# A change to a kernel

A Trainium2 kernel in raw Bass. Each change is traced through the code before it is run; then its result is given, and at the end why.

## The inputs

From the reference program:

~~~python
kernel_name = 'mk_adaln_d2_jaxref_r8_111f4b'
~~~

The reference program's inputs, by name, type and shape:

~~~text
L0_attn_x: float32 [8, 512, 128]
L0_attn_w_qkv: float32 [128, 384]
L0_attn_b_qkv: float32 [384]
L0_attn_w_proj: float32 [128, 128]
L0_attn_b_proj: float32 [128]
L0_ffn_W1: float32 [8, 256, 128]
L0_ffn_b1: float32 [8, 256]
L0_ffn_W2: float32 [8, 128, 256]
L0_ffn_b2: float32 [8, 128]
L0_ffn_Wg: float32 [8, 128]
L0_ffn_bg: float32 [8]
L0_c: float32 [8, 128]
L0_wmod: float32 [128, 768]
L1_attn_Wq: float32 [128, 768]
L1_attn_Wk: float32 [128, 768]
L1_attn_Wv: float32 [128, 1536]
L1_attn_Wg: float32 [128, 1536]
L1_attn_Wo: float32 [1536, 128]
L1_attn_conv_q: float32 [768, 4]
L1_attn_conv_k: float32 [768, 4]
L1_attn_conv_v: float32 [1536, 4]
L1_attn_Wgk: float32 [128, 12]
L1_attn_Wb: float32 [128, 12]
L1_attn_b_b: float32 [12]
L1_attn_A_log: float32 [12]
L1_attn_dt_bias: float32 [12]
L1_attn_g_norm_weight: float32 [128]
L1_ffn_router_w: float32 [128, 8]
L1_ffn_w1: float32 [128, 512]
L1_ffn_b1: float32 [512]
L1_ffn_w2: float32 [512, 128]
L1_ffn_b2: float32 [128]
L1_c: float32 [8, 128]
L1_wmod: float32 [128, 768]
~~~

## The kernel

This version passes the check below. Parts that the changes do not touch are left out, as marked.

~~~python
from contextlib import ExitStack
import concourse.bass as bass
from concourse import mybir
F32 = mybir.dt.float32
BF16 = mybir.dt.bfloat16
U32 = mybir.dt.uint32
ALU = mybir.AluOpType
ACT = mybir.ActivationFunctionType
AX = mybir.AxisListType
P = 128
MASKED = -1.0e30
ENTER, LEAVE = (0, 3), 4
# ... lines 13 to 19 stand in the diff
    "top_d": 1, "top_e": 1, "comb_ready": 1, "ct_ps": 1, "ct_sb": 1, "b2_ps": 1, "hid_ps": 16, "hid_sb": 16,
    "moe_ps": 8, "moe_acc": 8, "gb_ps": 1, "gb_z": 1, "gb_e": 1, "gk_ready": 1, "z_ps": 24, "tap0": 24, "taps": 24, "taps_added": 24,
# ... lines 22 to 28 stand in the diff
    "wo_done": 4, "rt_ps": 1, "rt_d": 1, "rt_e": 1, "rt_ready": 1, "f_ps": 4, "f_sb": 4, "f2_ps": 1,
}
def at(b, signal, k, ahead=0):
    return b * IN_ROW[signal.name] + ahead * IN_ROW[signal.name] + k
def wide(ap, shape):
    return ap.unsqueeze(len(ap.shape)).to_broadcast(shape)
def adaln_two_layers(nc, L0_attn_x, L0_attn_w_qkv, L0_attn_b_qkv, L0_attn_w_proj, L0_attn_b_proj, L0_ffn_W1, L0_ffn_b1,
                     L0_ffn_W2, L0_ffn_b2, L0_ffn_Wg, L0_ffn_bg, L0_c, L0_wmod, L1_attn_Wq, L1_attn_Wk, L1_attn_Wv,
                     L1_attn_Wg, L1_attn_Wo, L1_attn_conv_q, L1_attn_conv_k, L1_attn_conv_v, L1_attn_Wgk, L1_attn_Wb,
                     L1_attn_b_b, L1_attn_A_log, L1_attn_dt_bias, L1_attn_g_norm_weight, L1_ffn_router_w, L1_ffn_w1,
                     L1_ffn_b1, L1_ffn_w2, L1_ffn_b2, L1_c, L1_wmod, out):
    NB, T, D = L0_attn_x.shape
    NT = T // P
    HA, DA = 16, 8
    SA = DA ** -0.5
    PARTS = 3
# ... lines 45 to 47 left out
    HD, DK, DV = 12, 64, 128
    NP = HD // 2
    NG, GH = 3, 4
    NL, LH = 2, 6
    L_16, L_SB, L_PS = 3 * NL, 5 * NL, 8 * NL
    HS = [slice(0, 8, 2), slice(1, 8, 2), slice(8, 12)]
    BEFORE = [2, 2, 3]
# ... lines 55 to 61 left out
    with ExitStack() as ctx:
# ... lines 63 to 67 left out
        PS = [banks[:, 512 * i:512 * (i + 1)] for i in range(8)]
        def sig(name):
            return ctx.enter_context(nc.semaphore(name))
# ... lines 71 to 77 left out
        mask_q = sb("mask_q", [P, GH, P], BF16)
        mask_k = sb("mask_k", [P, GH, P], BF16)
# ... lines 80 to 140 left out
        pt = pt_a.rearrange("p (i h w) -> p i h w", i=2, h=HD)
# ... lines 142 to 145 left out
        rb, qse, dl, ob = heads(rb_a), heads(qse_a), heads(dl_a), heads(ob_a)
# ... lines 147 to 164 left out
        beta = sb("beta", [P, NT, HD])
        dec = sb("dec", [P, NT, 2, HD])
        neg_dec = sb("neg_dec", [P, NT, HD])
        dec_end = sb("dec_end", [P, NT, NP])
        ssq = sb("ssq", [P, NT, 2 * HD])
# ... lines 170 to 214 left out
        x_in, w_in, wc_in, gates_in = sig("x_in"), sig("w_in"), sig("wc_in"), sig("gates_in")
        v_pads = sig("v_pads")
        b2_gated, bp_gated, x_biased, lg_go = sig("b2_gated"), sig("bp_gated"), sig("x_biased"), sig("lg_go")
        xin_free, x_done, out_sent = sig("xin_free"), sig("x_done"), sig("out_sent")
        ln_var, ln_rstd, ln_xn, ln_ps, h_ready = [sig(n) for n in ("ln_var", "ln_rstd", "ln_xn", "ln_ps", "h_ready")]
        dve_step, act_step = sig("dve_step"), sig("act_step")
        qk_ps, qk_f, qk_parts, rest_made, v_ps, v_ready = [sig(n) for n in (
            "qk_ps", "qk_f", "qk_parts", "rest_made", "v_ps", "v_ready")]
        stacks_in = [sig("stacks_in_low"), sig("stacks_in_high")]
        parts_out = [sig("parts_out_q"), sig("parts_out_k")]
        s_ps, s_max, m_parts, m_ps, m_sb, m_out = [sig(n) for n in (
            "s_ps", "s_max", "m_parts", "m_ps", "m_sb", "m_out")]
        m_in = [sig("m_in_0"), sig("m_in_1")]
        st_ps, p_ready, pv_ps, y_sb, yt_ps, y_norm, y2_ps, y2_sb, proj_ps = [sig(n) for n in (
            "st_ps", "p_ready", "pv_ps", "y_sb", "yt_ps", "y_norm", "y2_ps", "y2_sb", "proj_ps")]
        lg_ps, top_d, top_e, comb_ready, ct_ps, ct_sb, b2_ps, hid_ps, hid_sb, moe_ps, moe_acc = [sig(n) for n in (
            "lg_ps", "top_d", "top_e", "comb_ready", "ct_ps", "ct_sb", "b2_ps", "hid_ps", "hid_sb", "moe_ps", "moe_acc")]
        gb_ps, gb_z, gb_e, gk_ready = [sig(n) for n in ("gb_ps", "gb_z", "gb_e", "gk_ready")]
        z_ps, tap0, taps, taps_added, qkv_t, vt_ps, v_tok = [sig(n) for n in (
            "z_ps", "tap0", "taps", "taps_added", "qkv_t", "vt_ps", "v_tok")]
        gm_ready, small_ps, kt_ps, qt_ps, dec_ready, k_sq, q_sq = [sig(n) for n in (
            "gm_ready", "small_ps", "kt_ps", "qt_ps", "dec_ready", "k_sq", "q_sq")]
        k_ss, q_ss, k_norm, q_norm, beta_ready, v_scaled, kd_ready = [sig(n) for n in (
            "k_ss", "q_ss", "k_norm", "q_norm", "beta_ready", "v_scaled", "kd_ready")]
# ... lines 239 to 244 stand in the diff
            "ks_ps", "r_ready", "qs_ps", "qse_ready", "yd_ps", "dl_ready", "pd_ps", "o_ready", "su_ps", "sd_ready", "s_ready")]
        gt_ps, gate_ready, osq_ready, ot_ready, of_ready, on_ready, og_ready, og_ps, ogt_ready, wo_ps, wo_done = [
            sig(n) for n in ("gt_ps", "gate_ready", "osq_ready", "ot_ready", "of_ready", "on_ready", "og_ready", "og_ps",
                             "ogt_ready", "wo_ps", "wo_done")]
        rt_ps, rt_d, rt_e, rt_ready, f_ps, f_sb, f2_ps = [sig(n) for n in (
            "rt_ps", "rt_d", "rt_e", "rt_ready", "f_ps", "f_sb", "f2_ps")]
        ln_bank = PS[0]
        qk_banks, v_bank = PS[0:2], PS[2]
        y2_bank, proj_bank = PS[4], PS[5]
        max_banks, y_bank, yt_bank = [PS[0], PS[7]], PS[5], PS[7]
        HALF = [(t, range(h, h + n)) for t, n in enumerate((8, 4, 2, 2)) for h in range(0, HG, n)]
        NU = len(HALF)
        UNITS = [(t, range(hs.start + HG * i, hs.stop + HG * i)) for i in range(2) for t, hs in HALF]
        def unit_banks(u):
            return [(1, 3), (3, 5)][u % 2] if u < NU else [(3, 5), (6, 8)][(u - NU) % 2]
        def unit_scores(u):
            t, hs = UNITS[u]
            a, z = unit_banks(u)
            per_bank = len(hs) // 2
# ... lines 264 to 289 left out
        low_banks, high_banks, ks_banks, su_banks = PS[0:3], PS[3:6], PS[5:8], PS[6:8]
# ... lines 291 to 301 left out
        for c in range(NT):
# ... lines 303 to 309 left out
            elif c:
# ... lines 311 to 391 left out
        def _(pe):
# ... lines 393 to 396 left out
            for i, (l, j) in enumerate([(l, j) for l in range(2) for j in (0, 1, 3, 4)]):
# ... lines 398 to 405 left out
            def transpose_norm(b, k):
                pe.wait_ge(ln_xn, at(b, ln_xn, k + 1))
                for t in range(NT):
                    last = tr(ln_bank[:, t * P:(t + 1) * P], xn[:, t, :], ident[:, :])
                last.then_inc(ln_ps, 1)
            def enter_norm(b, ahead):
                transpose_norm(b, ENTER[ahead])
            def enter_qkv(b, ahead):
                pe.wait_ge(h_ready, at(b, h_ready, ENTER[ahead] + 1))
# ... lines 415 to 421 left out
            def scores(b, ahead, u):
                t, hs = UNITS[u]
# ... lines 424 to 426 left out
                elif u == NU:
                    pe.wait_ge(stacks_in[1], at(b, stacks_in[1], 32, ahead))
                    pe.wait_ge(s_max, at(b, s_max, NU - 1, ahead))
                elif u != 1 and u != NU + 1:
                    pe.wait_ge(s_max, at(b, s_max, u - 1, ahead))
                e = (t + 1) * P
                per_bank = len(hs) // 2
                for i in range(2):
                    ps = PS[unit_banks(u)[0] + i][:, 0:per_bank * e].rearrange("p (h w) -> p h w", h=per_bank)
                    for j in range(per_bank):
                        h = hs[per_bank * i + j]
# ... lines 438 to 455 left out
            with pe.Fori(0, NB) as b:
                lowers = [0]
                def layer_norm(k):
# ... lines 459 to 462 left out
                    pe.wait_ge(h_ready, at(b, h_ready, k + 1))
# ... lines 464 to 469 left out
                def scores_t(h):
                    if h % HG == 0:
                        pe.wait_ge(m_in[h // HG], at(b, m_in[h // HG], 16))
                    for i, lot in enumerate(([0], [1], [2, 3])):
# ... lines 474 to 476 left out
                        elif h == HG:
                            pe.wait_ge(s_max, at(b, s_max, 2 * NU))
                        elif h:
# ... lines 480 to 599 left out
                def to_tokens(n):
# ... lines 601 to 605 left out
                    elif i >= 2:
# ... lines 607 to 610 left out
                def decays():
                    pe.wait_ge(gk_ready, at(b, gk_ready, 1))
                    steps_of = gk[:, :, :].rearrange("p c h -> p (c h)")
                    for k, mask in enumerate((upto, later, ones)):
# ... lines 615 to 617 left out
                def convolve(i):
                    tiles = lots(pe_stops)[i]
                    if i == 3:
                        pe.wait_ge(dt_ready, at(b, dt_ready, 2 * NG))
                    for n in range(tiles.start + (Z_LEAD if i else 0), min(tiles.stop + Z_LEAD, NCV)):
                        if n == Z_LEAD:
                            decays()
                        elif n == 2 * Z_LEAD:
# ... lines 626 to 639 left out
                def to_rows(c, first, done, banks):
                    for i, lot in enumerate((range(0, 4), range(4, NP))):
# ... lines 642 to 646 left out
                def keys(c):
                    if c == 0:
                        pe.wait_ge(qkv_t, at(b, qkv_t, NQK))
                    elif c == 1:
                        pe.wait_ge(pt_ready, at(b, pt_ready, NG))
# ... lines 652 to 655 left out
                    elif c > 2:
# ... lines 657 to 659 left out
                def queries(c):
                    if c == 1:
                        pe.wait_ge(pt_ready, at(b, pt_ready, NG))
                        keep_warm(5, 22)
                    to_rows(c, 0, qt_ps, q_banks(c))
                def mask(c):
                    pe.wait_ge(gm_ready, at(b, gm_ready, c + 1))
                    for g in range(NG):
                        if c == 0 and g == 0:
                            pe.wait_ge(dec_ready, at(b, dec_ready, 1))
                        elif c == 1 and g == 0:
                            pe.wait_ge(q_sq, at(b, q_sq, 2 * (c + 1)))
                        ps = l_banks(c)[g]
                        mm(ps[:, :], later[:, :], gm[:, GH * g:GH * (g + 1), :].rearrange("p h w -> p (h w)"), start=True, stop=False)
                        mm(ps[:, :], ident_bf[:, :], mask_k[:, :, :].rearrange("p h w -> p (h w)"), start=False, stop=True).then_inc(l_ps, 1)
                def key_row(g, j):
                    h = range(HD)[HS[g]][j]
                    return h, slice(DK * (h % 2), DK * (h % 2) + DK)
                def key_products(c, banks, with_first, done, ready):
                    sl = slice(c * P, (c + 1) * P)
                    for n, (g, j) in enumerate(BY_ROWS):
# ... lines 681 to 691 left out
                def gram(c):
                    if c == 0:
                        n = pe_stops[0] + Z_LEAD
                        pe.wait_ge(taps, at(b, taps, n - 2))
                        keep_warm(2 + n % 3, 20)
                    if c < 2:
                        pe.wait_ge(dt_ready, at(b, dt_ready, NG * (c + 1)))
                    else:
                        pe.wait_ge(o_ready, at(b, o_ready, NG * (c - 1)))
                    if c > 2:
                        pe.wait_ge(wo_done, at(b, wo_done, c - 2))
                    key_products(c, g_banks(c), NP, g_ps, lambda g: None)
                def attend(c):
                    def multiplied(g):
                        if c < 2:
                            pe.wait_ge(gd_ready, at(b, gd_ready, NG * c + g + 1))
                    key_products(c, qk2_banks(c), 0, qk2_ps, multiplied)
# ... lines 709 to 715 stand in the diff
                        pe.wait_ge(gd_ready, at(b, gd_ready, NG * (c + 2)))
                        pe.wait_ge(pt_ready, at(b, pt_ready, NG * (c + 2)))
                    else:
                        pe.wait_ge(o_ready, at(b, o_ready, NG * c))
                        pe.wait_ge(wo_done, at(b, wo_done, c - 1))
                    for s in range(8):
                        keep_warm(3, {3: 4, 4: 2, 6: 2}.get(s, 0))
                        for g in range(NL):
                            if s == 1:
                                pe.wait_ge(lv_16, at(b, lv_16, n16 + g + 1))
                            elif s == 3:
                                pe.wait_ge(lv_16, at(b, lv_16, n16 + 2 * NL + g + 1))
                            elif s == 4:
                                pe.wait_ge(lv_sb, at(b, lv_sb, nsb + g + 1))
                            elif s == 6:
                                pe.wait_ge(lv_sb, at(b, lv_sb, nsb + NL + g + 1))
                            elif s == 7:
# ... lines 733 to 736 left out
                            for j in range(LH):
# ... lines 738 to 745 left out
                                for q in (0, DK) if s != 4 else (0,):
                                    r = slice(q, q + DK)
                                    up, low = slice(q, q + 32), slice(q + 32, q + DK)
                                    if s == 0:
                                        out_at, lhs, rhs = ps[r, o:o + DK], bms[c % 2][r, h, r], t16[r, h, :]
                                    elif s == 1:
                                        out_at, lhs, rhs = ps[r, o:o + DK], ub[r, h, :], x16[r, h, :]
                                    elif s == 2:
                                        out_at, lhs, rhs = ps[r, o:o + DK], x16[r, h, :], ub[r, h, :]
                                    elif s == 3:
                                        out_at, lhs, rhs = ps[low, o:o + 32], bms[c % 2][up, h, low], tw[up, h, 0:32]
                                    elif s == 4:
# ... lines 758 to 761 left out
                            last.then_inc(lv_ps, 1)
                def gate_proj(c):
                    for g in range(NG):
                        if c + 2 < NT and g == 2:
                            pe.wait_ge(gd_ready, at(b, gd_ready, NG * (c + 3)))
                        elif c + 2 == NT and g == 2:
                            pe.wait_ge(o_ready, at(b, o_ready, NG * (c + 1)))
                        elif c + 1 == NT and g == 0:
                            pe.wait_ge(wo_done, at(b, wo_done, c - 1))
                        elif c + 1 == NT and g == 1:
# ... lines 772 to 774 left out
                def scan(c):
                    sl = slice(c * P, (c + 1) * P)
                    pe.wait_ge(s_ready, at(b, s_ready, 2 * c + 1))
                    if c + 1 == NT:
                        pe.wait_ge(h_ready, at(b, h_ready, ENTER[1] + 1))
# ... lines 780 to 784 left out
                    for name, done, banks in (("ks", ks_ps, ks_banks), ("qs", qs_ps, low_banks)):
                        if name == "qs" and c + 2 < NT:
                            pe.wait_ge(q_sq, at(b, q_sq, 2 * (c + 3)))
                            pe.wait_ge(dt_ready, at(b, dt_ready, NG * (c + 3)))
                        elif name == "qs" and c + 1 == NT:
                            pe.wait_ge(qk_f, at(b, qk_f, 2, 1))
                            pe.wait_ge(v_ready, at(b, v_ready, 1, 1))
                        for n, (g, j) in enumerate(BY_ROWS):
# ... lines 793 to 801 left out
                    for g in range(NG):
                        if g == 0 and c + 2 < NT:
                            pe.wait_ge(lv_sb, at(b, lv_sb, L_SB * (c + 1)))
                        if g == 0 and c == 0:
                            pe.wait_ge(x_zero, at(b, x_zero, 1))
                        pe.wait_ge(r_ready, at(b, r_ready, NG * c + g + 1))
                        ps = high_banks[g]
                        for j, h in enumerate(range(HD)[HS[g]]):
                            last = mm(ps[:, j * P:(j + 1) * P], xw[:, h, :], rb[:, h, :], start=True, stop=True)
                        last.then_inc(yd_ps, 1)
                    if c + 1 < NT:
                        pe.wait_ge(kd_ready, at(b, kd_ready, c + 1))
                        for i, lot in enumerate((range(0, 4), range(4, NP))):
                            pe.wait_ge(dl_ready, at(b, dl_ready, NG * c + (2 if i == 0 else 3)))
                            ps = su_banks[i]
                            for n in lot:
                                for s in range(2):
                                    last = mm(ps[DK * s:DK * (s + 1), n % 4 * DV:(n % 4 + 1) * DV], kd[:, c % 2, 2 * n + s, :],
                                              dl[:, 2 * n + s, :], start=True, stop=True)
                            last.then_inc(su_ps, 1)
                    for g in range(NG):
                        if c + 1 == NT:
                            pe.wait_ge(dl_ready, at(b, dl_ready, NG * c + g + 1))
                        pe.wait_ge(qse_ready, at(b, qse_ready, NG * c + g + 1))
                        ps = low_banks[g]
                        for j, h in enumerate(range(HD)[HS[g]]):
                            last = mm(ps[:, j * P:(j + 1) * P], pt[:, c % 2, h, :], dl[:, h, :], start=True, stop=True)
                        last.then_inc(pd_ps, 1)
                def project(c):
# ... lines 831 to 834 left out
                    for g in range(NG):
# ... lines 836 to 840 left out
                        for j in range(GH):
                            last = tr(ps[:, j * P:(j + 1) * P], og[:, GH * g + j, :], ident[:, :])
# ... lines 843 to 881 left out
        def _(dve):
            V = nc.vector
            pro = [0]
            def then(ins):
                pro[0] += 1
                ins.then_inc(dve_pro, 1)
# ... lines 888 to 917 left out
            def step():
                steps[0] += 1
                return at(row[0], dve_step, steps[0])
            def statistics(b, k, src):
# ... lines 922 to 932 left out
                V.tensor_tensor(mv[:, 1, :], mv[:, 1, :], mv[:, 2, :], ALU.add).then_inc(ln_var, 1)
            def normalise(b, k, src):
                dve.wait_ge(ln_rstd, at(b, ln_rstd, k + 1))
                for t in range(NT):
                    last = V.tensor_scalar(xn[:, t, :], src[:, t, :], mv[:, 0, t:t + 1], rstd[:, t:t + 1], ALU.subtract, ALU.mult)
                last.then_inc(ln_xn, 1)
            def modulate(b, k, dst, mod):
                dve.wait_ge(ln_ps, at(b, ln_ps, k + 1))
                V.tensor_scalar(dst, ln_bank[:, :], mod[:, 1:2], mod[:, 0:1], ALU.mult, ALU.add).then_inc(h_ready, 1)
# ... lines 942 to 954 left out
            def row_max(b, ahead, u):
                t, hs = UNITS[u]
                dve.wait_ge(s_ps, at(b, s_ps, u + 1, ahead))
                dst = mx[:, hs.start:hs.stop, t].rearrange("p (i h) -> p i h", i=2)
# ... lines 959 to 979 left out
            with dve.Fori(0, NB) as b:
# ... lines 981 to 994 left out
                for g in range(4):
# ... lines 996 to 999 left out
                    V.tensor_tensor(y_tok[:, :, 32 * g:32 * (g + 1)].rearrange("p c (h d) -> p c h d", d=DA), ps[:, :, :, 0:DA],
                                    wide(rec[:, :, :], [P, NT, 4, DA]), ALU.mult).then_inc(y_norm, 1)
# ... lines 1002 to 1079 left out
                V.reciprocal(beta[:, :, :], zb).then_inc(gk_ready, 1)
                def convolve(i):
                    for n in lots(tap_stops)[i]:
                        dve.wait_ge(tap0, at(b, tap0, n + 1))
                        ps, a = z_bank(n), acc[:, n % 4, :]
                        for k in (2, 3):
                            ins = V.scalar_tensor_tensor(a[:, k:T], ps[:, 0:T - k], conv[:, n, 3 - k:4 - k], a[:, k:T], ALU.mult, ALU.add)
                            if k < 3:
                                ins.then_inc(dve_step, 1)
                                dve.wait_ge(dve_step, step())
                        ins.then_inc(taps, 1)
                def keys(c):
                    dve.wait_ge(k_sq, at(b, k_sq, 2 * c + 2))
                    V.reduce_sum(ssq[:, c, HD:2 * HD], ksq.rearrange("p (h d) -> p h d", d=DK), AX.X).then_inc(k_ss, 1)
                def queries(c):
                    dve.wait_ge(q_sq, at(b, q_sq, 2 * c + 2))
                    V.reduce_sum(ssq[:, c, 0:HD], qsq.rearrange("p (h d) -> p h d", d=DK), AX.X).then_inc(q_ss, 1)
                def key_scale(c):
                    if c == 0:
# ... lines 1099 to 1110 stand in the diff
                        V.tensor_tensor(bms[c % 2][:, hs, :], g_banks(c)[g][:, :].rearrange("p (h t) -> p h t", h=GH), dt[:, hs, :], ALU.mult).then_inc(gd_ready, 1)
                def attend(c):
                    for g, hs in enumerate(HS):
                        dve.wait_ge(qk2_ps, at(b, qk2_ps, NG * c + g + 1))
                        V.tensor_tensor(pt[:, c % 2, hs, :], qk2_banks(c)[g][:, :].rearrange("p (h t) -> p h t", h=GH), dt[:, hs, :], ALU.mult).then_inc(pt_ready, 1)
                def subst(c):
                    dve.wait_ge(b_in, at(b, b_in, 16 * (c + 1)))
                    if c:
                        dve.wait_ge(t_out, at(b, t_out, 32 * c))
                    V.tensor_copy(blk_t[:, :], eye16[:, :]).then_inc(dve_step, 1)
                    dve.wait_ge(dve_step, step())
                    cols = blk_t[:, :].rearrange("p (k c) -> p c k", c=BS)
                    a = blk[:, :].rearrange("p (k i) -> p i k", i=BS)
                    for i in range(1, BS):
                        tmp = blk_tmp[0:NBK * HD, 0:i * i].rearrange("p (c k) -> p c k", k=i)
                        V.tensor_tensor(tmp, cols[:, 0:i, 0:i], a[:, i, 0:i].unsqueeze(1).to_broadcast([NBK * HD, i, i]), ALU.mult).then_inc(dve_step, 1)
# ... lines 1127 to 1129 left out
                    V.tensor_copy(blk_x[:, :].rearrange("p (c k) -> p c k", k=BS), cols).then_inc(t_ready, 1)
                def levels(c):
                    dve.wait_ge(t_in, at(b, t_in, 16 * 16 * (c + 1)))
                    for s in range(3):
                        for g in range(NL):
                            hs = slice(LH * g, LH * (g + 1))
                            dve.wait_ge(lv_ps, at(b, lv_ps, L_PS * c + NL * s + g + 1))
                            ps = level_bank(s, g)[:, 0:LH * DK].rearrange("p (h t) -> p h t", h=LH)
                            if s == 0:
                                if c == 0 and g == 0:
                                    dve.wait_ge(z_ps, at(b, z_ps, NCV))
                                ins = V.tensor_tensor(ub[:, hs, :], ps, mask16d[:, :].unsqueeze(1).to_broadcast([P, LH, DK]), ALU.mult)
                            elif s == 1:
# ... lines 1143 to 1146 left out
                                V.tensor_tensor(xw[0:DK, hs, 0:DK], x16[0:DK, hs, :], ps[0:DK], ALU.subtract)
                                ins = V.tensor_tensor(xw[DK:P, hs, DK:P], x16[DK:P, hs, :], ps[DK:P], ALU.subtract)
                            else:
                                ins = V.tensor_tensor(tw[:, hs, :], t16[:, hs, :], ps, ALU.subtract)
                            ins.then_inc(lv_16, 1)
                def scan(c):
                    dve.wait_ge(v_scaled, at(b, v_scaled, c + 1))
                    for g in range(NG):
                        dve.wait_ge(ks_ps, at(b, ks_ps, NG * c + g + 1))
                        ps = ks_banks[g]
                        for j, h in enumerate(range(HD)[HS[g]]):
                            ins = V.scalar_tensor_tensor(rb[:, h, :], ps[:, j * P:(j + 1) * P], neg_dec[:, c, h:h + 1], v_all[:, c, h, :], ALU.mult, ALU.add)
                        ins.then_inc(r_ready, 1)
                    if c + 1 < NT:
                        dve.wait_ge(sd_ready, at(b, sd_ready, c + 1))
                        for i in range(2):
# ... lines 1163 to 1165 left out
                            ns = slice(4 * i, min(4 * i + 4, NP))
                            n = ns.stop - ns.start
                            V.tensor_tensor(state[:, ns, :], su_banks[i][:, 0:n * DV].rearrange("p (n v) -> p n v", n=n), sdec[:, ns, :], ALU.add).then_inc(s_ready, 1)
                    for g, hs in enumerate(HS):
# ... lines 1170 to 1173 left out
                        V.tensor_tensor(ob[:, hs, :], low_banks[g][:, :].rearrange("p (h t) -> p h t", h=GH), qse[:, hs, :], ALU.add).then_inc(o_ready, 1)
# ... lines 1175 to 1186 left out
                def square(c):
                    for g, hs in enumerate(HS):
                        dve.wait_ge(osq_ready, at(b, osq_ready, c + g + 1))
                        last = V.reduce_sum(fac[:, 0, hs], osq[:, hs, :], AX.X)
# ... lines 1191 to 1193 left out
                def scale(c):
# ... lines 1195 to 1197 left out
                    if c + 1 < NT:
                        V.tensor_tensor(ob, ob, wide(fac[:, 1, :], [P, HD, DV]), ALU.mult).then_inc(on_ready, 1)
                    else:
                        for g in range(NG):
                            dve.wait_ge(og_ready, at(b, og_ready, c + g + 1))
                            hs = slice(GH * g, GH * (g + 1))
                            V.tensor_tensor(og[:, hs, :], og[:, hs, :], wide(fac[:, 1, hs], [P, GH, DV]), ALU.mult).then_inc(on_ready, 1)
# ... lines 1205 to 1234 left out
                V.tensor_tensor(ex, logits, wide(tot, [P, NT, NE]), ALU.subtract).then_inc(rt_d, 1)
# ... lines 1236 to 1243 left out
                V.tensor_tensor(p2, top[:, :, 0:2], wide(r1, [P, NT, 2]), ALU.mult).then_inc(dve_step, 1)
# ... lines 1245 to 1249 left out
                V.tensor_tensor(p2, p2, wide(r1, [P, NT, 2]), ALU.mult).then_inc(dve_step, 1)
# ... lines 1251 to 1270 left out
        def _(act):
            A = nc.scalar
# ... lines 1273 to 1284 left out
            def step():
                steps[0] += 1
                return at(row[0], act_step, steps[0])
            def deviation(b, k):
                act.wait_ge(ln_var, at(b, ln_var, k + 1))
                A.activation(lnv[:, :], mv[:, 1, :], ACT.Ln, scale=1.0 / D, bias=eps5[:, 0:1]).then_inc(act_step, 1)
                act.wait_ge(act_step, step())
                A.activation(rstd[:, :], lnv[:, :], ACT.Exp, scale=-0.5).then_inc(ln_rstd, 1)
# ... lines 1293 to 1306 left out
            with act.Fori(0, NB) as b:
# ... lines 1308 to 1311 left out
                def copy_maxima(i):
                    act.wait_ge(m_ps, at(b, m_ps, i + 1))
                    A.copy(m_t[:, i, :], max_banks[i][0:MR, 0:P // 2].bitcast(BF16)).then_inc(m_sb, 1)
                def copy_y(g):
                    act.wait_ge(pv_ps, at(b, pv_ps, g + 1))
                    A.copy(y32[:, g, :], y_bank[:, :]).then_inc(y_sb, 1)
                copy_maxima(0)
                for h in range(HA):
# ... lines 1320 to 1322 left out
                    for i, n in enumerate((T, T - P, T - 2 * P + P)):
# ... lines 1324 to 1332 left out
                A.copy(y_t, y2_bank[:, :]).then_inc(y2_sb, 1)
# ... lines 1334 to 1336 left out
                for n in range(NE * HT):
                    if n == 2 * HT:
                        act.wait_ge(ct_ps, at(b, ct_ps, 1))
                        A.copy(comb_t[:, :], comb_bank[0:NE, :]).then_inc(ct_sb, 1)
# ... lines 1341 to 1348 left out
                A.activation(az, az, ACT.Exp).then_inc(act_step, 1)
                act.wait_ge(act_step, step())
# ... lines 1351 to 1363 left out
                def copy_v(i):
                    act.wait_ge(vt_ps, at(b, vt_ps, i + 1))
                    A.copy(v_all[:, :, i, :], vt_bank(i)[:, :].rearrange("p (c v) -> p c v", c=NT)).then_inc(v_tok, 1)
                def decays():
                    act.wait_ge(small_ps, at(b, small_ps, 1))
                    sums = dec_bank[:, 0:3 * NT * HD].rearrange("p (k c h) -> p k c h", k=3, c=NT)
                    for k in range(2):
                        A.activation(dec[:, :, k, :], sums[:, k, :, :], ACT.Exp)
# ... lines 1372 to 1389 left out
                def keys(c):
                    if c:
                        act.wait_ge(kd_ready, at(b, kd_ready, c))
                    for i, n in enumerate((512, 256)):
                        act.wait_ge(kt_ps, at(b, kt_ps, 2 * c + i + 1))
                        ps = k_banks(c)[i]
                        A.copy(ktok[:, 512 * i:512 * i + n], ps[:, 0:n])
                        A.activation(ksq[:, 512 * i:512 * i + n], ps[:, 0:n], ACT.Square).then_inc(k_sq, 1)
                def queries(c):
                    for i, n in enumerate((512, 256)):
                        act.wait_ge(qt_ps, at(b, qt_ps, 2 * c + i + 1))
                        A.activation(qsq[:, 512 * i:512 * i + n], q_banks(c)[i][:, 0:n], ACT.Square).then_inc(q_sq, 1)
                def key_scale(c):
                    act.wait_ge(k_ss, at(b, k_ss, c + 1))
                    A.activation(ssq[:, c, HD:2 * HD], ssq[:, c, HD:2 * HD], ACT.Ln, bias=eps6[:, 0:1]).then_inc(act_step, 1)
                    act.wait_ge(act_step, step())
                    A.activation(rn[:, c, HD:2 * HD], ssq[:, c, HD:2 * HD], ACT.Exp, scale=0.5).then_inc(act_step, 1)
                    act.wait_ge(act_step, step())
                    A.activation(ssq[:, c, HD:2 * HD], ssq[:, c, HD:2 * HD], ACT.Exp, scale=-1.0).then_inc(k_norm, 1)
                def query_scale(c):
                    act.wait_ge(q_ss, at(b, q_ss, c + 1))
                    A.activation(ssq[:, c, 0:HD], ssq[:, c, 0:HD], ACT.Ln, bias=eps6[:, 0:1]).then_inc(act_step, 1)
                    act.wait_ge(act_step, step())
                    A.activation(rn[:, c, 0:HD], ssq[:, c, 0:HD], ACT.Exp, scale=-0.5).then_inc(q_norm, 1)
                def mask(c):
                    for g in range(NG):
                        act.wait_ge(l_ps, at(b, l_ps, NG * c + g + 1))
                        if c and g == 0:
                            act.wait_ge(pt_ready, at(b, pt_ready, NG * c))
                        A.activation(dt[:, GH * g:GH * (g + 1), :].rearrange("p h t -> p (h t)"), l_banks(c)[g][:, :], ACT.Exp).then_inc(dt_ready, 1)
                def levels(c):
                    lower = [(slice(32, 64), slice(0, 32)), (slice(96, P), slice(64, 96))]
                    for s in range(3, 8):
                        for g in range(NL):
                            hs = slice(LH * g, LH * (g + 1))
                            act.wait_ge(lv_ps, at(b, lv_ps, L_PS * c + NL * s + g + 1))
                            ps = level_bank(s, g)[:, 0:LH * DK].rearrange("p (h t) -> p h t", h=LH)
                            if s == 3:
                                for r, q in lower:
                                    ins = A.copy(u32[r, hs, :], ps[r, :, 0:32])
                            elif s == 4:
                                r, q = lower[0]
                                ins = A.mul(tw[r, hs, q], ps[r, :, q], -1.0)
                            elif s == 5:
                                for r, q in lower:
                                    ins = A.mul(xw[q, hs, r], ps[q, :, 32:DK], -1.0)
                            elif s == 6:
                                ins = A.copy(u64[DK:P, hs, :], ps[DK:P])
                            else:
                                ins = A.mul(xw[0:DK, hs, DK:P], ps[0:DK], -1.0)
                            ins.then_inc(lv_sb, 1)
                def gate_silu(c):
                    nc.scalar.preload_act_table_set("silu_and_others")
                    for g in range(NG):
                        act.wait_ge(gt_ps, at(b, gt_ps, NG * c + g + 1))
                        A.activation(gate(c)[:, GH * g:GH * (g + 1), :].rearrange("p h v -> p (h v)"), gate_banks(c)[g][:, :], ACT.Silu).then_inc(gate_ready, 1)
                    nc.scalar.preload_act_table_set(EXP_LN)
                def scan(c):
                    for g in range(NG):
                        act.wait_ge(qs_ps, at(b, qs_ps, NG * c + g + 1))
                        ps = low_banks[g]
                        for j, h in enumerate(range(HD)[HS[g]]):
                            ins = A.mul(qse[:, h, :], ps[:, j * P:(j + 1) * P], dec[:, c, 0, h:h + 1])
# ... lines 1453 to 1462 stand in the diff
                        A.activation(osq[:, hs, :], ob[:, hs, :], ACT.Square).then_inc(osq_ready, 1)
                def rms(c):
                    act.wait_ge(ot_ready, at(b, ot_ready, c + 1))
                    A.activation(fac[:, 0, :], fac[:, 0, :], ACT.Ln, scale=1.0 / DV, bias=eps5[:, 0:1]).then_inc(act_step, 1)
                    act.wait_ge(act_step, step())
                    A.activation(fac[:, 2, :], fac[:, 0, :], ACT.Exp, scale=-0.5).then_inc(of_ready, 1)
                def project(c):
                    act.wait_ge(o_ready, at(b, o_ready, NG * (c + 1)))
                    for g in range(NG):
                        act.wait_ge(og_ps, at(b, og_ps, NG * c + g + 1))
                        A.copy(ogt[:, GH * g:GH * (g + 1), :], og_banks[g][:, :].rearrange("p (h t) -> p h t", h=GH)).then_inc(ogt_ready, 1)
                walk = {"conv": convolve, "values": values, "keys": keys, "queries": queries, "key_scale": key_scale, "query_scale": query_scale,
                        "mask": mask, "levels": levels, "gate": gate_silu, "scan": scan, "square": square, "rms": rms, "project": project,
                        "enter_stats": lambda ahead: enter_stats(b, ahead), "enter_qkv": lambda ahead: enter_qkv(b, ahead)}
                for name, c in act_stages:
                    if name in walk:
# ... lines 1479 to 1489 left out
        def _(pool):
            G = nc.gpsimd
            pro = [0]
            def then(ins):
                pro[0] += 1
                ins.then_inc(pool_pro, 1)
                pool.wait_ge(pool_pro, pro[0])
            def keep(ap, pattern, base, step, fill, op=ALU.is_ge):
                return G.affine_select(out=ap, in_=ap, compare_op=op, fill=fill, base=base, pattern=pattern, channel_multiplier=step)
            m16 = mask16[:, :].rearrange("p (q k i) -> p q k i", q=4, k=2)
            G.memset(ident[:, :], 0.0)
            G.memset(ident_bf[:, :], 0.0)
            G.memset(ones[:, :], 1.0)
            G.memset(v_pad[:, 1:32 - DA], 0.0)
            G.memset(v_pad[:, 0:1], 1.0)
            G.memset(later[:, :], 1.0)
            G.memset(upto[:, :], 1.0)
            G.memset(mask_q[:, :, :], 0.0)
            G.memset(mask_k[:, :, :], 0.0)
            G.memset(m16[:, :, 0, :], 1.0)
            G.memset(m16[:, :, 1, :], 0.0)
            G.memset(eye16[:, :], 0.0)
            G.memset(eps5[:, :], 1e-5)
            then(G.memset(eps6[:, :], 1e-6))
            G.memset(eye16[:, 0:BS * BS:BS + 1], 1.0)
# ... lines 1515 to 1518 left out
            keep(mask_q[:, :, :], [[0, GH], [-1, P]], 0, 1, MASKED)
            keep(mask_k[:, :, :], [[0, GH], [1, P]], 0, -1, MASKED)
            then(keep(mask16[:, :].rearrange("p (q i) -> p q i", q=4), [[-32, 4], [0, 32]], -16, 1, 0.0))
            G.iota(iota8[:, :], pattern=[[1, NE]], base=0, channel_multiplier=0, allow_small_or_imprecise_dtypes=True)
            then(keep(mask16[:, :].rearrange("p (q i) -> p q i", q=4), [[32, 4], [0, 32]], 31, -1, 0.0))
            G.tensor_copy(mask16d[0:DK, :], mask16[0:DK, 0:DK])
            G.tensor_copy(mask16d[DK:P, :], mask16[DK:P, DK:P]).then_inc(masks_made, 1)
            def parts(b, ahead, i):
# ... lines 1527 to 1530 left out
                G.tensor_tensor(qkp[:, i, 0, :], f, one, ALU.mult).then_inc(qk_parts, 1)
                pool.wait_ge(qk_parts, at(b, qk_parts, PARTS * i + 1, ahead))
                G.tensor_tensor(rest[:, :], f, qkp[:, i, 0, :], ALU.subtract).then_inc(rest_made, 1)
                pool.wait_ge(rest_made, at(b, rest_made, 2 * i + 1, ahead))
                G.tensor_tensor(qkp[:, i, 1, :], rest[:, :], one, ALU.mult).then_inc(qk_parts, 1)
                pool.wait_ge(qk_parts, at(b, qk_parts, PARTS * i + 2, ahead))
                G.tensor_tensor(rest[:, :], rest[:, :], qkp[:, i, 1, :], ALU.subtract).then_inc(rest_made, 1)
                pool.wait_ge(rest_made, at(b, rest_made, 2 * i + 2, ahead))
                G.tensor_tensor(qkp[:, i, 2, :], rest[:, :], one, ALU.mult).then_inc(qk_parts, 1)
# ... lines 1540 to 1544 left out
            def enter_qkv(b, ahead):
# ... lines 1546 to 1550 left out
                G.tensor_tensor(v32[:, :, :, DA:32], pad, pad, ALU.mult).then_inc(v_pads, 1)
            enter_q(0, 0)
            enter_k(0, 0)
            enter_qkv(0, 0)
            pool.wait_ge(consts_in, CONSTS)
            with pool.Fori(0, NB) as b:
                pool.wait_ge(gates_in, at(b, gates_in, 16))
                G.tensor_tensor(gated[:, 1, :], b2f[:, :], gates[:, 3, :], ALU.mult).then_inc(b2_gated, 1)
                G.tensor_tensor(gated[:, 0, :], bproj[:, :], gates[:, 0, :], ALU.mult).then_inc(bp_gated, 1)
                pool.wait_ge(bp_gated, at(b, bp_gated, 1))
                pool.wait_ge(ln_xn, at(b, ln_xn, 1))
                G.tensor_tensor(xin[:, :, :], xin[:, :, :], gated[:, 0, :].unsqueeze(1).to_broadcast([P, NT, D]), ALU.add).then_inc(x_biased, 1)
                def convolve(i):
                    for n in lots(add_stops)[i]:
                        pool.wait_ge(taps, at(b, taps, n + 1))
                        G.tensor_tensor(acc[:, n % 4, 1:T], acc[:, n % 4, 1:T], acc2[:, n % 3, 0:T - 1], ALU.add).then_inc(taps_added, 1)
                def mask(c):
                    if c == 0:
                        pool.wait_ge(gk_ready, at(b, gk_ready, 1))
# ... lines 1570 to 1577 stand in the diff
                        G.tensor_tensor(bms[c % 2][:, hs, :], bms[c % 2][:, hs, :], wide(beta[:, c, hs], [P, GH, P]), ALU.mult).then_inc(bm_ready, 1)
                    pool.wait_ge(dec_ready, at(b, dec_ready, 1))
                    pool.wait_ge(k_sq, at(b, k_sq, 2 * (c + 1)))
                    if c >= 2:
                        pool.wait_ge(su_ps, at(b, su_ps, 2 * (c - 1)))
                    G.tensor_tensor(kd[:, c % 2, :, :], ktok.rearrange("p (h d) -> p h d", d=DK), wide(dec[:, c, 1, :], [P, HD, DK]), ALU.mult).then_inc(kd_ready, 1)
                def scan(c):
# ... lines 1585 to 1600 stand in the diff
                    pool.wait_ge(yd_ps, at(b, yd_ps, NG * (c + 1)))
                    pool.wait_ge(o_ready, at(b, o_ready, NG * (c + 1)))
                    G.tensor_tensor(osq, ob, ob, ALU.mult).then_inc(osq_ready, 1)
                def scale(c):
                    if c + 1 < NT:
                        pool.wait_ge(on_ready, at(b, on_ready, c + 1))
                        pool.wait_ge(gate_ready, at(b, gate_ready, NG * (c + 1)))
                        G.tensor_tensor(og, ob, gate(c)[:, :, :], ALU.mult).then_inc(og_ready, 1)
                    else:
                        for g in range(NG):
                            hs = slice(GH * g, GH * (g + 1))
                            pool.wait_ge(gate_ready, at(b, gate_ready, NG * c + g + 1))
                            if g == 0:
                                pool.wait_ge(o_ready, at(b, o_ready, NG * NT))
                            pool.wait_ge(og_ps, at(b, og_ps, NG * c))
                            G.tensor_tensor(og[:, hs, :], ob[:, hs, :], gate(c)[:, hs, :], ALU.mult).then_inc(og_ready, 1)
# ... lines 1617 to 1623 left out
        def _(sp):
# ... lines 1625 to 1627 left out
            def enter_parts(b, ahead):
                of_q = stack_rows[0][0:KS].rearrange("(n r d) h t -> n r h d t", n=PARTS, r=PARTS)
                of_k = stack_rows[1][0:KS].rearrange("(r n d) h t -> n r h d t", n=PARTS, r=PARTS)
                for i, rows in enumerate((of_q, of_k)):
# ... lines 1632 to 1638 left out
                for i in range(2):
                    for stack, source, out in zip((q_stack, k_stack), stack_rows, parts_out):
                        if i == 0:
                            sp.wait_ge(out, at(b, out, IN_ROW[out.name], ahead))
                        hs = slice(8 * i, 8 * i + 8)
                        sp.dma_start(stack[:, hs, :], source[:, hs, :]).then_inc(stacks_in[i], 16)
# ... lines 1645 to 1658 left out
            sp.wait_ge(spare_rows, 32)
            sp.wait_ge(out_sent, 16)
            enter_parts(0, 0)
            sp.wait_ge(rows_out, 16)
            with sp.Fori(0, NB) as b:
                maxima(b, 0)
                sp.wait_ge(x_done, at(b, x_done, 1))
                sp.dma_start(gates[:, :, :].rearrange("p i d -> p (i d)"),
                                gate_rows[bass.ds(b, 1), :].rearrange("a n -> (a n)").partition_broadcast(P)).then_inc(gates_in, 16)
                sp.wait_ge(weights_out, 32)
                sp.dma_start(w1t.rearrange("p n m -> p (n m)"), w1_bounce).then_inc(w_in, 16)
                sp.dma_start(w2t.rearrange("p n m -> p (n m)"), w2_bounce).then_inc(w_in, 16)
                nq, nv = HD * DK, HD * DV
                sp.dma_start(wconv[:, 0:nq], L1_attn_Wq).then_inc(wc_in, 16)
                sp.dma_start(wconv[:, nq:2 * nq], L1_attn_Wk).then_inc(wc_in, 16)
                sp.dma_start(wconv[:, 2 * nq:2 * nq + nv], L1_attn_Wv).then_inc(wc_in, 16)
# ... lines 1675 to 1681 stand in the diff
                    sp.wait_ge(b_out, at(b, b_out, 16 * NBK * (c + 1)))
                    sp.dma_start(blk[:, :], b_bounce.rearrange("q h j i -> (q h) (j i)")).then_inc(b_in, 16)
                    sp.wait_ge(t_ready, at(b, t_ready, c + 1))
                    sp.dma_start(t_bounce[0].rearrange("q h i k -> (q h) (i k)"), blk_t[:, :]).then_inc(t_out, 16)
                    sp.dma_start(t_bounce[1].rearrange("q h i k -> (q h) (i k)"), blk_x[:, :]).then_inc(t_out, 16)
                    sp.wait_ge(t_out, at(b, t_out, 32 * (c + 1)))
                    for q in range(NBK):
                        r, d = slice(BS * q, BS * (q + 1)), slice(BS * q % DK, BS * q % DK + BS)
                        sp.dma_start(t16[r, :, d], t_bounce[0, q].rearrange("h i k -> i h k")).then_inc(t_in, 16)
                        sp.dma_start(x16[r, :, d], t_bounce[1, q].rearrange("h i k -> i h k")).then_inc(t_in, 16)
                enter_parts(b, 1)
            for i in range(2):
                sp.wait_ge(stacks_in[i], at(NB, stacks_in[i], 32))
_INS = ['L0_attn_x', 'L0_attn_w_qkv', 'L0_attn_b_qkv', 'L0_attn_w_proj', 'L0_attn_b_proj', 'L0_ffn_W1', 'L0_ffn_b1', 'L0_ffn_W2',
        'L0_ffn_b2', 'L0_ffn_Wg', 'L0_ffn_bg', 'L0_c', 'L0_wmod', 'L1_attn_Wq', 'L1_attn_Wk', 'L1_attn_Wv', 'L1_attn_Wg',
        'L1_attn_Wo', 'L1_attn_conv_q', 'L1_attn_conv_k', 'L1_attn_conv_v', 'L1_attn_Wgk', 'L1_attn_Wb', 'L1_attn_b_b',
# ... lines 1698 to 1716 left out
~~~

## The check

Each version is built for the chip and then run in the instruction-level simulator with its race detector on. The run must end, and the outputs must be finite and agree with the reference within bounds. A version can fail by a data race, a semaphore race, a deadlock, NaN or inf, wrong values, a read of memory that it has not written, or a refusal by the build. The simulator fills memory that was never written with NaN and refuses most reads of bytes that still belong to an earlier tile.

## Change 1, to the kernel above

~~~diff
--- before.py
+++ after.py
@@ -13,7 +13,7 @@
 EXP_LN = "natural_log_exp_and_others"
 IN_ROW = {
     "x_in": 16, "b2_gated": 1, "bp_gated": 1, "x_biased": 1, "w_in": 32, "wc_in": 48, "gates_in": 16, "v_pads": 1, "xin_free": 1, "x_done": 1, "out_sent": 16,
-    "ln_var": 4, "ln_rstd": 4, "ln_xn": 4, "ln_ps": 4, "h_ready": 4, "dve_step": 215, "act_step": 21, "pool_step": 0,
+    "ln_var": 4, "ln_rstd": 4, "ln_xn": 4, "ln_ps": 4, "h_ready": 4, "dve_step": 219, "act_step": 21, "pool_step": 0,
     "qk_ps": 2, "qk_f": 2, "qk_parts": 6, "rest_made": 4, "v_ps": 1, "v_ready": 1, "parts_out_q": 144, "parts_out_k": 144, "stacks_in_low": 32, "stacks_in_high": 32, "s_ps": 22,
     "s_max": 22, "m_parts": 2, "m_ps": 2, "m_sb": 2, "m_out": 32, "m_in_0": 16, "m_in_1": 16, "st_ps": 48,
     "p_ready": 48, "pv_ps": 4, "y_sb": 4, "yt_ps": 4, "y_norm": 4, "y2_ps": 1, "y2_sb": 1, "proj_ps": 1, "lg_ps": 1,
@@ -22,7 +22,7 @@
     "qkv_t": 24, "vt_ps": 12, "v_tok": 12, "gm_ready": 4, "small_ps": 1, "kt_ps": 8, "qt_ps": 8, "dec_ready": 1,
     "k_sq": 8, "q_sq": 8, "k_ss": 4, "q_ss": 4, "k_norm": 4, "q_norm": 4, "beta_ready": 4, "v_scaled": 4, "kd_ready": 4, "lower_ps": 16, "l_ps": 12,
     "dt_ready": 12, "g_ps": 12, "gd_ready": 12, "qk2_ps": 12, "pt_ready": 12,
-    "bm_ready": 12, "b_out": 512, "b_in": 64, "t_ready": 4, "t_out": 128, "t_in": 1024, "x_zero": 1, "lv_ps": 64, "lv_16": 24,
+    "bm_ready": 6, "dt_scaled": 6, "pt_scaled": 2, "b_out": 512, "b_in": 64, "t_ready": 4, "t_out": 128, "t_in": 1024, "x_zero": 1, "lv_ps": 64, "lv_16": 24,
     "lv_sb": 40, "ks_ps": 12, "r_ready": 12, "qs_ps": 12, "qse_ready": 12, "yd_ps": 12, "dl_ready": 12, "pd_ps": 12,
     "o_ready": 12, "su_ps": 6, "sd_ready": 3, "s_ready": 7, "gt_ps": 12, "gate_ready": 12, "osq_ready": 6,
     "ot_ready": 4, "of_ready": 4, "on_ready": 6, "og_ready": 6, "og_ps": 12, "ogt_ready": 12, "wo_ps": 4,
@@ -239,6 +239,7 @@
         lower_ps = sig("lower_ps")
         l_ps, dt_ready, g_ps, gd_ready, qk2_ps, pt_ready, bm_ready = [sig(n) for n in (
             "l_ps", "dt_ready", "g_ps", "gd_ready", "qk2_ps", "pt_ready", "bm_ready")]
+        dt_scaled, pt_scaled = sig("dt_scaled"), sig("pt_scaled")
         b_out, b_in, t_ready, t_out, t_in = [sig(n) for n in ("b_out", "b_in", "t_ready", "t_out", "t_in")]
         x_zero, lv_ps, lv_16, lv_sb, lv_go = [sig(n) for n in ("x_zero", "lv_ps", "lv_16", "lv_sb", "lv_go")]
         ks_ps, r_ready, qs_ps, qse_ready, yd_ps, dl_ready, pd_ps, o_ready, su_ps, sd_ready, s_ready = [sig(n) for n in (
@@ -709,7 +710,8 @@
                 def levels(c):
                     n16, nsb = L_16 * c, L_SB * c
                     pe.wait_ge(t_in, at(b, t_in, 16 * 16 * (c + 1)))
-                    pe.wait_ge(bm_ready, at(b, bm_ready, NG * (c + 1)))
+                    if c >= 2:
+                        pe.wait_ge(gd_ready, at(b, gd_ready, NG * (c + 1)))
                     if c == 0:
                         pe.wait_ge(taps, at(b, taps, NCV))
                     if c + 1 < NT:
@@ -1099,12 +1101,16 @@
                         dve.wait_ge(dec_ready, at(b, dec_ready, 1))
                         V.tensor_scalar(neg_dec[:, :, :], dec[:, :, 0, :], -1.0, None, ALU.mult)
                     dve.wait_ge(k_norm, at(b, k_norm, c + 1))
-                    V.tensor_tensor(beta[:, c, :], beta[:, c, :], ssq[:, c, HD:2 * HD], ALU.mult).then_inc(beta_ready, 1)
+                    V.tensor_tensor(beta[:, c, :], beta[:, c, :], ssq[:, c, HD:2 * HD], ALU.mult).then_inc(dve_step, 1)
+                    dve.wait_ge(dve_step, step())
+                    V.tensor_tensor(dec[:, c, 1, :], dec[:, c, 1, :], beta[:, c, :], ALU.mult).then_inc(beta_ready, 1)
                 def gram(c):
                     for g, hs in enumerate(HS):
                         dve.wait_ge(g_ps, at(b, g_ps, NG * c + g + 1))
-                        if g != 1:
+                        if c < 2 and g != 1:
                             dve.wait_ge(dt_ready, at(b, dt_ready, NG * c + BEFORE[g]))
+                        elif g != 1:
+                            dve.wait_ge(dt_scaled, at(b, dt_scaled, NG * (c - 2) + BEFORE[g]))
                         if c >= 2 and g == 0:
                             dve.wait_ge(lv_ps, at(b, lv_ps, L_PS * (c - 2) + 7 * NL))
                             dve.wait_ge(b_out, at(b, b_out, 16 * NBK * (c - 1)))
@@ -1453,10 +1459,7 @@
                         ins.then_inc(qse_ready, 1)
                     for g in range(NG):
                         act.wait_ge(yd_ps, at(b, yd_ps, NG * c + g + 1))
-                        ps = high_banks[g]
-                        for j, h in enumerate(range(HD)[HS[g]]):
-                            ins = A.mul(dl[:, h, :], ps[:, j * P:(j + 1) * P], beta[:, c, h:h + 1])
-                        ins.then_inc(dl_ready, 1)
+                        A.copy(dl[:, HS[g], :], high_banks[g][:, :].rearrange("p (h v) -> p h v", h=GH)).then_inc(dl_ready, 1)
                 def square(c):
                     for g, hs in enumerate(HS):
                         act.wait_ge(o_ready, at(b, o_ready, NG * c + g + 1))
@@ -1570,8 +1573,14 @@
                     else:
                         pool.wait_ge(l_ps, at(b, l_ps, NG * c))
                     G.tensor_tensor(gm[:, :, :], upto[:, :].unsqueeze(1).to_broadcast([P, HD, P]), wide(gk[:, c, :], [P, HD, P]), ALU.mult).then_inc(gm_ready, 1)
+                def scale_decays(c):
+                    pool.wait_ge(beta_ready, at(b, beta_ready, c + 1))
+                    for g in range(NG):
+                        hs = slice(GH * g, GH * (g + 1))
+                        pool.wait_ge(dt_ready, at(b, dt_ready, NG * c + g + 1))
+                        G.tensor_tensor(dt[:, hs, :], dt[:, hs, :], wide(beta[:, c, hs], [P, GH, P]), ALU.mult).then_inc(dt_scaled, 1)
                 def gram(c):
-                    for g, hs in enumerate(HS):
+                    for g, hs in enumerate(HS if c < 2 else ()):
                         pool.wait_ge(gd_ready, at(b, gd_ready, NG * c + g + 1))
                         if g == 0:
                             pool.wait_ge(beta_ready, at(b, beta_ready, c + 1))
@@ -1585,16 +1594,22 @@
                     if c + 1 < NT:
                         pool.wait_ge(s_ready, at(b, s_ready, 2 * c + 1))
                         G.tensor_tensor(sdec, state[:, :, :], wide(dec_end[:, c, :], [P, NP, DV]), ALU.mult).then_inc(sd_ready, 1)
+                    if c + 2 < NT:
+                        scale_decays(c + 2)
                 def levels(c):
                     if c == 0:
                         pool.wait_ge(qkv_t, at(b, qkv_t, NCV))
                         pool.wait_ge(gm_ready, at(b, gm_ready, 3))
                         zero = v_pad[DK:P, 1:2].unsqueeze(1).to_broadcast([P - DK, HD, DK])
                         G.tensor_tensor(xw[DK:P, :, 0:DK], zero, zero, ALU.mult).then_inc(x_zero, 1)
+                        for i in range(2):
+                            pool.wait_ge(pt_ready, at(b, pt_ready, NG * (i + 1)))
+                            G.tensor_tensor(pt[:, i, :, :], pt[:, i, :, :], wide(beta[:, i, :], [P, HD, P]), ALU.mult).then_inc(pt_scaled, 1)
                 def scale_v(c):
                     pool.wait_ge(v_tok, at(b, v_tok, HD))
                     if c == 0:
                         pool.wait_ge(x_zero, at(b, x_zero, 1))
+                        pool.wait_ge(pt_scaled, at(b, pt_scaled, 2))
                     pool.wait_ge(k_norm, at(b, k_norm, c + 1))
                     G.tensor_tensor(v_all[:, c, :, :], v_all[:, c, :, :], wide(rn[:, c, HD:2 * HD], [P, HD, DV]), ALU.mult).then_inc(v_scaled, 1)
                 def rms(c):
@@ -1675,7 +1690,10 @@
                 maxima(b, 1)
                 tokens(b, 1)
                 for c in range(NT):
-                    sp.wait_ge(bm_ready, at(b, bm_ready, NG * (c + 1)))
+                    if c < 2:
+                        sp.wait_ge(bm_ready, at(b, bm_ready, NG * (c + 1)))
+                    else:
+                        sp.wait_ge(gd_ready, at(b, gd_ready, NG * (c + 1)))
                     for q in range(NBK):
                         r = slice(BS * q, BS * (q + 1))
                         sp.dma_start(b_bounce[q].rearrange("h j i -> j h i"), bms[c % 2][r, :, r]).then_inc(b_out, 16)
~~~

### Trace

1. Hunks in order.
- IN_ROW: `dve_step` 215→219; `bm_ready` 12→6; new `dt_scaled` 6, `pt_scaled` 2.
- Two new semaphores.
- PE `levels`: `bm_ready` wait dropped; `gd_ready` ≥ 3(c+1) for c≥2.
- DVE `key_scale`: the `beta` multiply bumps `dve_step`; new `dec[:, c, 1, :] *= beta` bumps `beta_ready`.
- DVE `gram`: c≥2 waits on `dt_scaled` instead of `dt_ready`.
- ACT `scan`: `dl` becomes a plain copy of `high_banks[g]`.
- Pool: new `scale_decays` (`dt *= beta`); `bms` scaling only for c<2; `scan` calls `scale_decays(c+2)`; `levels(0)` scales `pt[:, 0]`, `pt[:, 1]`; `scale_v(0)` waits on `pt_scaled`.
- SP: `bm_ready` for c<2, `gd_ready` for c≥2.

2. Counts, with NT=4 (`k_ss` is 4 per row). `dve_step` gains one per `key_scale`: 215+4=219. `bm_ready` 2×3=6. `dt_scaled`: scan(0) and scan(1) give 3 each, 6. `pt_scaled` 2. Every constant matches.

3. Algebra. `dl` loses `beta` along its partition (key token). Its readers are the `su` matmul with `kd` and the `pd` matmul with `pt`, both contracting over that partition. `kd` gains `beta` through `dec[:, c, 1, :]`. `pt` gains it directly for c<2 and through `dt` for c≥2. `bms` gains it on Pool for c<2 and through `dt` for c≥2. Each product carries `beta` once. The stages for chunk c+2 share `dt`, and both `gram` and `attend` read the scaled values. The arithmetic holds up to rounding.

4. New DVE instruction. It reads `beta`, written by the previous DVE op; `dve.wait_ge(dve_step, step())` orders the two. `dec` comes from ACT `decays`, and `dec_ready` is waited at c==0. The neighbour `V.tensor_scalar(neg_dec, dec[:, :, 0, :])` reads the k=0 slice, disjoint from k=1. Operands are fp32 SBUF on all partitions, legal.

5. Does Pool's `kd` read `dec[:, c, 1, :]` after DVE scales it? The read is the last op of Pool `gram`. Before the change the loop held `if g == 0: pool.wait_ge(beta_ready, at(b, beta_ready, c + 1))` for every c. Now the loop runs over `HS if c < 2 else ()`.
- c=0, 1: the wait stays and precedes `kd`. Closed.
- c=2, 3: the loop is empty. The waits that go are `gd_ready` 3c+g+1 and `beta_ready` c+1. What remains is `dec_ready` 1, `k_sq` 2(c+1) and `su_ps` ≥ 2(c−1), which is 2 for c=2 and 4 for c=3.
- `su_ps` 2 comes from PE scan(0), after `yd` matmuls that wait on `r_ready` from DVE scan(0). That alone does not place `key_scale(2)` earlier.
- `scale_decays(2)` inside Pool scan(0) waits `beta_ready` ≥ 3. If Pool `gram(2)` follows Pool scan(0), the order holds.
- The stage list is left out. The passing waits constrain it: the old Pool `gram(2)` waited `gd_ready` 7, which needs `g_ps` from PE gram(2), which waits `o_ready` ≥ 3 from DVE scan(0), which waits `sd_ready` ≥ 1 from Pool scan(0). So Pool scan(0) precedes Pool gram(2), or the passing kernel would hang. Likewise gram(3) follows scan(1), where `beta_ready` ≥ 4 is waited. The read of `dec` is ordered.

6. Other losses in Pool gram for c≥2. `kd[:, c%2]` is rewritten after `su_ps` covers chunk c−2. `ktok` is covered by `k_sq`, incremented by the Square that follows the ACT copy, an unchanged pair. ACT `keys(c+1)` still waits on `kd_ready`. The dropped `gd_ready` wait protected only the `bms` op.

7. `scale_decays(c)` writes `dt[:, 4g:4g+4]` after `dt_ready` 3c+g+1 (7, 8, 9 for c=2). ACT `mask(c)` had waited `pt_ready` ≥ 3c, so older DVE readers are finished. DVE gram(2): g=0 reads heads 0,2,4,6 and waits `dt_scaled` 2 (heads 0–7); g=1 reads 1,3,5,7; g=2 waits 3. For c=3 the values are 5, 6. `attend(c)` has no own wait on `dt` and relies on following `gram(c)` on DVE, whose g=2 wait covers all twelve heads. ACT `mask(3)` overwrites `dt` after `pt_ready` ≥ 9, which follows `dt_scaled` 3. The next row's `mask(0)` follows `dec_ready` through PE, long after attend(3).

8. PSUM side of the swapped wait: `dt_scaled` follows `dt_ready`, so DVE gram still knows ACT has finished with `l_banks`. Nothing is weakened.

9. Deadlock at `scale_decays(2)` in Pool scan(0)? It needs `beta_ready` 3 and `dt_ready` 9.
- PE scan(0) already waits `dt_ready` ≥ 9 and `q_sq` ≥ 6 before `qs`, so mask(2) is ahead of scan(0) on PE. It needs `gm_ready` 3, which Pool `levels(0)` waits on itself, so Pool mask(2) is earlier.
- For c=1, `dt_ready` 12 needs Pool mask(3) before Pool scan(1). Pool mask(3) placed after scan(1) is not excluded by the old code, since the old scan(1) blocked only on `s_ready` 3. The stage list decides; the printed lines show no cycle.
- `beta_ready` 3 needs DVE `key_scale(2)`, which needs ACT keys(2) and `kd_ready` 2 from Pool gram(1). PE levels(0) formerly aside, `sd_ready` is posted before `scale_decays`, so DVE scan(0) is not held. A later DVE `key_scale(2)` delays Pool work such as `rms(0)` or `scale_v(1)`; a hang arises if DVE waits on those before `key_scale(2)`. The order is left out.

10. Pool `levels(0)` waits `pt_ready` 3 and 6. PE levels(0) waits `pt_ready` ≥ 6, so attend(1) is early. Is `beta[:, 1, :]` final? Pool needs `beta_ready` ≥ 2, waited in Pool gram(1). Whether gram(1) precedes levels(0) on Pool is in the unseen list. A second chain exists: `pt_ready` 6 follows DVE attend(1), and it covers `beta` if `key_scale(1)` comes earlier on DVE. This is open on the printed lines, with chunks 0 and 1 evidently run as a prologue before levels.

11. PE `pd` reads `pt[:, c%2]`: `pt_scaled` 2 → `scale_v(0)` → `v_scaled` → DVE `r_ready` → PE `yd` → `pd`. Ordered for c=0 and c=1. DVE attend(2) rewrites `pt[:, 0]` after PE gram(2) waited `o_ready` 3, which follows `pd_ps` of chunk 0.

12. PE `levels` without `bm_ready`: for c<2, `t_in` follows SP's wait on `bm_ready` 3(c+1) through `b_out`, `b_in`, `t_ready`, `t_out`. For c≥2, `gd_ready` covers `bms` for PE and for SP's DMA. DVE's rewrite of `bms[c%2]` waits `b_out` 128(c−1), which follows `bm_ready` of chunk c−2.

13. ACT copy into `dl[:, HS[g], :]`: a strided head slice of four heads against the bank viewed as [P,4,128], heads in the same order `j`. The `yd_ps` wait precedes it, and `dl_ready` still counts 3 per chunk. It follows the `qse` multiplies, which touch other banks.

14. Weighing. Counts, algebra and all printed orderings close. The riskiest new access is Pool's `kd` read of the scaled `dec[:, c, 1, :]` for c≥2, closed by `pool.wait_ge(beta_ready, ...)` in `scale_decays` together with the stage order derived in step 5. The `beta[:, 1, :]` read in Pool `levels(0)` and the blocking in step 9 depend on lines left out. The version is expected to pass.

Verdict before the run: it passes the check (chance of passing: 66 in 100).

### Result

The version failed with a data race.

~~~text
RaceCondition: Serialization hazard (Pool instruction with Q7 core 0 reading SBUF partitions 64-79 then Pool instruction with Q7 core 4 reading SBUF partitions 64-79): the earlier instruction is Pool instruction #81 and engine Pool is only synchronized with Pool instructions through #80 when the current instruction issues; two Q7 cores both reading, or both writing, the same 16 SBUF partitions at the same time can corrupt data and hang the Pool engine (seen on trn2 hardware). Make the Pool engine wait for the earlier instruction's completion before it issues the current one.
Earlier instruction:
I-6043 :  PL TensorTensor wait:S[gm_ready]>=R[Pool_tmp_6040] out=[dt.float32@arena_set+1388544:[[21504, 64], [128, 12], [1, 64]]] in=[dt.float32@v_pad_set+1537:[[24, 64], [0, 12], [0, 64]], dt.float32@v_pad_set+1537:[[24, 64], [0, 12], [0, 64]]] op=AluOpType.mult  update:S[x_zero]++1
Current instruction:
I-6045 :  PL TensorTensor wait:S[pt_ready]>=R[Pool_tmp_5972] out=[dt.float32@arena_set+3072:[[21504, 128], [1, 1536]]] in=[dt.float32@arena_set+3072:[[21504, 128], [1, 1536]], dt.float32@beta_set:[[48, 128], [1, 12], [0, 128]]] op=AluOpType.mult  update:S[pt_scaled]++1
~~~

## Trying a fix

The message names two neighbouring instructions of Pool `levels(0)`. #81 is the zeroing of `xw[DK:P, :, 0:DK]`, which reads `v_pad` from partition 64 and bumps `x_zero`. Counted from that start partition, Q7 core 0 serves 64-79. The current instruction is the change's new `pt` multiply over 128 partitions from 0, where core 4 serves 64-79. Its only wait, `pt_ready`, comes from DVE and does not cover #81, so Pool is synchronized only through #80. The added loop set the fault off: the existing Pool wait on `x_zero` stands later, in `scale_v(0)`. The repair must make Pool wait for `x_zero` before the first multiply. One wait ahead of the loop serves both multiplies. The other Pool operations that the change adds start at partition 0, so their cores match each other.

~~~diff
--- before.py
+++ after.py
@@ -1603,4 +1603,5 @@
                         zero = v_pad[DK:P, 1:2].unsqueeze(1).to_broadcast([P - DK, HD, DK])
                         G.tensor_tensor(xw[DK:P, :, 0:DK], zero, zero, ALU.mult).then_inc(x_zero, 1)
+                        pool.wait_ge(x_zero, at(b, x_zero, 1))
                         for i in range(2):
                             pool.wait_ge(pt_ready, at(b, pt_ready, NG * (i + 1)))
~~~

The new wait counts #81's completion, so no core can still be reading or writing 64-79 for it when the `pt` multiply issues. `x_zero` rises once per row, as `IN_ROW` states, and the awaited instruction is already issued, so no count changes and no cycle is added. What remains is a fault hidden behind this one: the read of `beta[:, 1, :]` in `levels(0)`, or blocking in `scale_decays`, both resting on the left-out stage order. A pass is more likely than not. Chance of passing: 75 in 100.

The patched version passed the check.

The run confirms that Pool's wait on `x_zero` before the `pt` loop removes the reported hazard and that no other fault showed; the patched version was not run on a chip. The patch cures the fault and keeps the whole change. It gives up only the overlap between the zeroing and the first `pt` multiply. The wait on `x_zero` in `scale_v(0)` is now redundant and harmless.

## Why change 1 failed

The tensors are disjoint, yet two Q7 cores must not both read, or both write, the same 16 partitions at once; that rule comes from the message. The Trainium skill (GPSIMD Engine Reference) says consecutive Pool instructions are no barrier between cores. In the passing kernel, `scale_v(0)` waited on the zeroing before its own 128-partition `v_all` operation. The message reports corruption and hangs on trn2 hardware.

The trace in hindsight. Step 10 visited Pool `levels(0)` but asked only "Is `beta[:, 1, :]` final?". It never looked at the instruction directly before the new `pt` loop, and so left unexamined whether Pool operations on disjoint tensors need ordering. Step 11 quoted `pt_scaled` in `scale_v(0)` and passed over the neighbouring `pool.wait_ge(x_zero, at(b, x_zero, 1))`. There Pool waits on its own operation, although `v_all` does not touch `xw`. That wait, with `zero = v_pad[DK:P, 1:2]` starting at partition 64, showed a guard after a part-partition operation. Step 14 therefore ranked the wrong access as riskiest, and its claim that "all printed orderings close" is false.

Step 8 holds whichever banks `l_banks` and `g_banks` name, because each `dt_scaled` increment follows Pool's wait on the matching `dt_ready`. The counts of step 2 hold. The lines behind the points left open in steps 9 and 10 stand unchanged in the patched version, which ran clean in the simulator.

To carry over. When an instruction is added on GpSimd, compare its start partition and its partition range with those of every earlier Pool instruction whose completion Pool has not yet waited for. The Q7 cores are counted from the start partition, so different starts can put two cores on the same 16 partitions. Where both would read, or both would write, those partitions, Pool must first wait for the earlier instruction's completion, directly, through a chain of waits or by an explicit drain, even when the tensors are disjoint.
